# A change to a kernel

A Trainium2 kernel in raw Bass. Each change is traced through the code before it is run; then its result is given, and at the end why.

## The inputs

The reference program's inputs, by name, type and shape:

~~~text
L0_attn_x: float32 [2, 1024, 128]
L0_attn_Wq: float32 [128, 128]
L0_attn_bq: float32 [128]
L0_attn_Wk: float32 [128, 128]
L0_attn_bk: float32 [128]
L0_attn_Wv: float32 [128, 128]
L0_attn_bv: float32 [128]
L0_attn_Wm: float32 [128, 128]
L0_attn_bm: float32 [128]
L0_ffn_Wg: float32 [16, 128]
L0_ffn_We_gate: float32 [16, 64, 128]
L0_ffn_We_up: float32 [16, 64, 128]
L0_ffn_We_down: float32 [16, 128, 64]
L0_ffn_Ws_gate: float32 [256, 128]
L0_ffn_Ws_up: float32 [256, 128]
L0_ffn_Ws_down: float32 [128, 256]
L0_ffn_Wsg: float32 [1, 128]
~~~

## The kernel

This version passes the check below. Parts that the changes do not touch are left out, as marked.

~~~python
import concourse.bass as bass
from concourse import mybir
from contextlib import ExitStack
F32 = mybir.dt.float32
F32R = mybir.dt.float32r
BF16 = mybir.dt.bfloat16
U32 = mybir.dt.uint32
ALU = mybir.AluOpType
ACT = mybir.ActivationFunctionType
AX = mybir.AxisListType
P = 128
D = 128
B, S = 2, 1024
T = B * S
NT = T // P
CH = 512
TC = CH // P
NCH = T // CH
E, MH, SH = 16, 64, 256
EH = E * MH + SH
NF = EH // P
NR = E + 1
H, HS = 16, 8
SCALE = HS ** -0.5
NQ = 4
HQ = H // NQ
TB = S // P
CB = S // CH
PRODUCTS = [(0, 0), (0, 1), (1, 0), (1, 1), (0, 2), (2, 0)]
GROUP = P // 2
PAIRS = HQ // 2
ROWS = len(PRODUCTS) * HS
SHIFT = ROWS
VC = HS + 1
EPS = 1e-5
STORES = 2 * len(PRODUCTS)
BIG = -1e30
BOTH = -1
DIAGONAL = [(i, p) for i in range(TC) for p in ([BOTH] if 2 * (i + 1) * P <= CH else range(PAIRS))]
HALF0 = [(0, p, i, 0) for i, p in DIAGONAL]
HALF1 = [t for i in range(TC) for t in [(1, p, i, 1) for i1, p in DIAGONAL if i1 == i] + [(1, p, i, 0) for p in range(PAIRS)]]
OLD = 2
TURNS = HALF0[:OLD] + ["max1"] + HALF0[OLD:] + HALF1[:1] + ["max0"] + HALF1[1:]
NTURN = len(TURNS)
UNITS = [(cc, j) for cc in range(CB) for j in range(TC * (cc + 1))]
NU = len(UNITS)
NN = B * NQ
def unit_shape(cc, j):
    q0 = max(CH * cc, P * j)
    return q0, CH * (cc + 1) - q0, P * j >= CH * cc
def turn_no(N, k):
    if N == NN:
        return NN * NTURN - 1
    return N * NTURN + k - (1 if N or k > OLD else 0)
TURNS_AT = {(0, 0): (0,), (0, 2): (1,), (1, 1): (2,), (1, 2): (3,), (1, 3): (4,), (3, 0): (5,), (3, 1): (6,),
            (4, 1): (7,), (4, 3): (8, 9), (5, 1): (10,), (5, 3): (11,), (6, 2): (12,), (6, 3): (13,), (7, 1): (14,),
            (7, 2): (15,), (8, 0): (16,), (8, 1): (17,), (8, 3): (18,), (9, 2): (19,), (9, 3): (20,), (11, 1): (21,)}
VALUES_AT = {(0, 2): 10, (1, 0): 11, (3, 1): 0, (4, 1): 1, (5, 0): 2, (5, 3): 3, (6, 2): 4, (7, 1): 5, (8, 0): 6,
             (9, 0): 7, (10, 0): 8, (11, 1): 9}
EARLY = TURNS.index("max0")
NPB = 4
NSTACK = 6
G_BANK, U_BANKS, C_BANK, EXTRA_BANK, Y_BANK, FRONT_BANK, SIDE_BANK = 0, (1, 2), 3, 4, 6, 5, 7
O_BANK, A_BANKS, ST_BANKS = 0, ((1, 2), (3, 4)), (5, 6, 7)
LAST_EXTRA_BANK = 4
SPREAD_BANKS = (1, 2, 3)
PROJ_BANKS = (1, 2, 3)
FRONT_BANK2 = 3
EARLY_KS = [k for k in range(EARLY) if k != OLD]
EARLY_TURNS = len(EARLY_KS)
EARLY_BANKS = (4, 5)
def tiles_of(u):
    if 2 * unit_shape(*UNITS[u])[1] <= CH:
        return [range(PAIRS), range(PAIRS, HQ)]
    return [(0,), (2,), (1,), (3,)]
TILES = [(u, x, heads) for u in range(NU) for x, heads in enumerate(tiles_of(u))]
NTILE = len(TILES)
FIRST_TILE = [[v for v, x, heads in TILES].index(u) for u in range(NU)]
def tile_no(U, x):
    return U // NU * NTILE + FIRST_TILE[U % NU] + x
NLAST = tile_no((NN - 1) * NU + 2, 0)
def early_at():
    places = [(2, 0), (3, 0), (4, 0), (5, 0), (6, 0), (7, 0), (8, 0)]
    return dict(zip((((NCH - 1, f), half) for f, half in places), EARLY_KS, strict=True))
EARLY_AT = early_at()
OUT_TURNS = {(0, 0): (2, 0), (0, 2): (2, 2), (0, 8): (3, 0), (1, 0): (3, 2)}
OUT_NORMS = {(0, 1): (2, 0), (0, 3): (2, 2), (0, 9): (3, 0), (1, 1): (3, 2)}
OUT_BACK = {(0, 4): 2, (1, 2): 3}
OUT_COPY = {(0, 5): 2, (1, 3): 3}
OUT_PROJECT = {(0, 6): 2, (1, 4): 3}
OUT_ADD = {(0, 7): 2, (1, 5): 3}
SECOND_Y = {(CB, 0): 0, (CB, 4): 1, (NCH - 1, 4): 2}
def first_lag(use, c):
    return 1 if use == 0 and c == 0 else 0
SPREAD = (2, 3)
SPREAD_USES = (1,)
PIECES = ((0, 1), (1, 2), (2, 4), (4, 8))
def spread(use, c):
    return use in SPREAD_USES and c in SPREAD
def piece_of(f):
    return next(i for i, (lo, hi) in enumerate(PIECES) if lo <= f < hi)
def u_bank(use, g):
    if spread(use, g // NF):
        return SPREAD_BANKS[(g - SPREAD[0] * NF) % len(SPREAD_BANKS)]
    return U_BANKS[g % NF % 2]
def g_bank(use, g):
    first = SPREAD[0] * NF + (2 if use == 0 else 0)
    extra_free = use in SPREAD_USES and g >= first and (use == 1 or g // NF == SPREAD[0])
    return EXTRA_BANK if extra_free and g % 2 == 0 else G_BANK
def stats_block(use, c):
    return 9 if not spread(use, c + 2) else 6 if use == 0 and c == 0 else 7
def c_bank(use, g):
    extra_free = g // NF < CB if use == 0 else g // NF >= CB
    return EXTRA_BANK if extra_free and g % 2 else C_BANK
def st_bank(i):
    if i < NLAST:
        return ST_BANKS[i % len(ST_BANKS)]
    place = (i - NLAST) % st_ring(i)
    return st_bank(NLAST - len(ST_BANKS) + place - 1) if place else LAST_EXTRA_BANK
def st_ring(i):
    return len(ST_BANKS) + (i >= NLAST)
def banks_of(a):
    return EARLY_BANKS if a < EARLY_TURNS else A_BANKS[a % len(A_BANKS)]
def turns_before(a):
    return a if a < EARLY_TURNS else max(EARLY_TURNS, a - len(A_BANKS) + 1)
def macaron(nc, x_in, w_gate, w_up, w_down, w_route, Wq, bq, Wk, bk, Wv, bv, Wm, bm, out):
    ctx = ExitStack()
    with ctx:
        def sb(name, shape, dt=F32):
            return ctx.enter_context(nc.sbuf_tensor(name, shape, dt))
        def sem(name):
            return ctx.enter_context(nc.semaphore(name))
        x = sb("x", [P, NT, D])
        wgh = sb("wgh", [P, NF, P], F32R)
        wgl = sb("wgl", [P, NF, P], F32R)
        wuh = sb("wuh", [P, NF, P], F32R)
        wul = sb("wul", [P, NF, P], F32R)
        wrh = sb("wrh", [P, NR], F32R)
        wrl = sb("wrl", [P, NR], F32R)
        wdh = sb("wdh", [P, NF, D], F32R)
        wdl = sb("wdl", [P, NF, D], F32R)
        wq = sb("wq", [P, P])
        wk = sb("wk", [P, P])
        wv = sb("wv", [P, P])
        wm = sb("wm", [P, P])
        bqk = sb("bqk", [P, 2])
        bqs = sb("bqs", [P, 1])
        bvc = sb("bvc", [P, 1])
        bmb = sb("bmb", [P, P])
        ident = sb("ident", [P, P])
        identb = sb("identb", [P, P], BF16)
        sel = sb("sel", [P, NF, P], BF16)
        iota_e = sb("iota_e", [P, E])
        neg_half = sb("neg_half", [P, TC])
        table_probe = sb("table_probe", [P, TC])
        mask = sb("mask", [P, P], BF16)
        eye2 = sb("eye2", [P, 2, P], BF16)
        mask2 = sb("mask2", [P, 2, P], BF16)
        st = sb("st", [P, 2, TC, 6])
        mv = sb("mv", [P, 2, TC, 2])
        ve = sb("ve", [P, 2, TC])
        rstd = sb("rstd", [P, 2, TC])
        nmean = sb("nmean", [P, 2, TC])
        shift = sb("shift", [P, 2, TC])
        xn = sb("xn", [P, 2, TC, D])
        xTh = sb("xTh", [P, 2, CH], F32R)
        xTl = sb("xTl", [P, 2, CH], F32R)
        xTa = sb("xTa", [P, CH])
        lgT = sb("lgT", [NR, CH])
        lg = sb("lg", [P, TC, NR])
        mx8 = sb("mx8", [P, TC, 8])
        ix8 = sb("ix8", [P, TC, 8], U32)
        ixf = sb("ixf", [P, TC, 2])
        dz = sb("dz", [P, 2, TC])
        th = sb("th", [P, 2, TC])
        rw = sb("rw", [P, 3, TC])
        e1 = sb("e1", [P, TC, E])
        e2 = sb("e2", [P, TC, E])
        cf = sb("cf", [P, TC, NR])
        cr = sb("cr", [P, TC, NR])
        cp = sb("cp", [P, TC, 3, NR], BF16)
        cT = sb("cT", [P, 2, CH], BF16)
        Qs = sb("Qs", [P, NSTACK, CB, PAIRS, CH], BF16)
        Ks = sb("Ks", [P, NSTACK, CB, PAIRS, CH], BF16)
        pads = sb("pads", [B * CB * NQ * 2, 2, CH], BF16)
        Vs = sb("Vs", [P, B, TB, H, VC])
        mmx = sb("mmx", [P, 2, 2, HQ, TC])
        m2 = sb("m2", [P, 2, HQ, TC, 2])
        srow = sb("srow", [HQ * TC, 2, 2, P], BF16)
        oT = sb("oT", [P, B, NQ, S])
        rec = sb("rec", [P, TC, H])
        at, atT = xn[:, 1, :, :], xTa
        pr = sb("pr", [P, NPB, HQ, CH])
        hh = sb("hh", [P, 2, CH], F32R)
        hl = sb("hl", [P, 2, CH], F32R)
        hid = pr[:].rearrange("p b h t -> p (b h) t")
        sg, su, hid_h, yT = hid[:, 0:2, :], hid[:, 2:5, :], hid[:, 5:7, :], hid[:, 7, :]
        TAIL = NCH * NF - 2
        stacks4 = [v[:, 0:4].rearrange("p s c h t -> p (s c h t)").bitcast(F32).rearrange("p (f t) -> p f t", t=CH) for v in (Qs, Ks)]
        stacks2 = [v[:, 4:6].rearrange("p s c h t -> p (s c h t)").bitcast(F32).rearrange("p (f t) -> p f t", t=CH) for v in (Qs, Ks)]
        def c_tiles(use, c, lo, hi):
            if lo == NF - 2:
                return hid[:, 2 + c - SPREAD[0], :].unsqueeze(1)
            if use == 1:
                return stacks4[c - SPREAD[0]][:, lo:hi, :]
            if c == SPREAD[0]:
                return hid[:, 8 + lo:8 + hi, :]
            return stacks2[lo // 4][:, lo % 4:(hi - 1) % 4 + 1, :]
        def hidden(use, g):
            return hid[:, 8, :] if use == 1 and g == TAIL + 1 else hid_h[:, g % 2, :]
        spare0 = oT[:, 0, :, :].rearrange("p n t -> p (n t)")
        wg_in = spare0[:, 0:EH].rearrange("p (f q) -> p f q", q=P)
        wu_in = spare0[:, EH:2 * EH].rearrange("p (f q) -> p f q", q=P)
        wd_in = spare0[:, 2 * EH:3 * EH].rearrange("p (f d) -> p f d", d=D)
        wr_in = spare0[:, 3 * EH:3 * EH + NR]
        spare = [oT[:, b, :, :].rearrange("p n t -> p (n t)") for b in range(2)]
        qf = [v[:, 0:2 * CH].rearrange("p (s t) -> p s t", s=2) for v in spare]
        qr = [v[:, 2 * CH:4 * CH].rearrange("p (s t) -> p s t", s=2) for v in spare]
        qp = [v[:, 4 * CH:7 * CH].bitcast(BF16).rearrange("p (s a t) -> p s a t", s=2, a=3) for v in spare]
        ps = ctx.enter_context(nc.psum_tensor("ps", [P, 8, CH], F32))
        rows = nc.dram_tensor("rows", [2, B, CB, NQ, 2, GROUP, PAIRS, CH], BF16, kind="Internal").ap()
        cd = nc.dram_tensor("cd", [2, NCH, NR, CH], F32, kind="Internal").ap()
        out_v = out.rearrange("(n p) d -> p n d", p=P)
        x_first_loaded = sem("x_first_loaded")
        x_rest_loaded = sem("x_rest_loaded")
        wr_loaded = sem("wr_loaded")
        wg_loaded, wu_loaded, wd_loaded = sem("wg_loaded"), sem("wu_loaded"), sem("wd_loaded")
        high_parts = sem("high_parts")
        wrl_ready = sem("wrl_ready")
        low_parts = sem("low_parts")
        wdl_ready = sem("wdl_ready")
        attn_w_loaded = sem("attn_w_loaded")
        const_step = sem("const_step")
        neg_half_done = sem("neg_half_done")
        sel_copied = sem("sel_copied")
        ident_done, iota_done, sel_done = sem("ident_done"), sem("iota_done"), sem("sel_done")
        pads_done = sem("pads_done")
        cT_zeroed = sem("cT_zeroed")
        pads_loaded = sem("pads_loaded")
        vpads_done = sem("vpads_done")
        mask_done = sem("mask_done")
        vstep = sem("vstep")
        out_stored = sem("out_stored")
        hl_tail_ready = sem("hl_tail_ready")
        yT_half_ready, yb_half_psum, y_half_added = sem("yT_half_ready"), sem("yb_half_psum"), sem("y_half_added")
        FFN_SEMS = ("ve_ready", "pow_done", "shift_ready", "xn_ready", "xT_psum", "xTh_ready", "xTl_ready", "lgT_psum", "lgT_ready",
                    "lg_psum", "lg_read", "dz_ready", "th_ready", "cp_ready", "cT_psum", "cT_ready",
                    "g_psum", "u_psum", "c_psum", "sg_ready", "su_done", "h_ready", "hh_ready", "hl_ready",
                    "h_used",
                    "yT_ready", "yb_psum", "y_added")
        ffn_sems = [{n: sem(f"{n}{k}") for n in FFN_SEMS} for k in range(2)]
        c_stored = [sem(f"c_stored{k}") for k in range(2)]
        c_spread = [[[sem(f"c_spread{k}{c}{i}") for i in range(len(PIECES) + 1)] for c in SPREAD] for k in range(2)]
        bqs_ready = sem("bqs_ready")
        ve2_ready, pow2_done, xn2_ready = sem("ve2_ready"), sem("pow2_done"), sem("xn2_ready")
        shift2_ready = sem("shift2_ready")
        xTa_psum, xTa_ready = sem("xTa_psum"), sem("xTa_ready")
        qk_psum, v_psum = sem("qk_psum"), sem("v_psum")
        qf_ready, part0_ready = sem("qf_ready"), sem("part0_ready")
        rest_ready = sem("rest_ready")
        part1_ready, part2_ready = sem("part1_ready"), sem("part2_ready")
        v_ready = sem("v_ready")
        parts_stored = [sem(f"parts_stored{k}") for k in range(NCH)]
        stack_loaded = [[sem(f"stack_loaded{c}{n}") for n in range(NQ)] for c in range(CB)]
        pieces_loaded = sem("pieces_loaded")
        shift_loaded = [sem(f"shift_loaded{h}") for h in range(2)]
        a_psum, a_done, max1_ready = sem("a_psum"), sem("a_done"), sem("max1_ready")
        st_psum, exp_done, p_masked, pv_done = sem("st_psum"), sem("exp_done"), sem("p_masked"), sem("pv_done")
        o_ready = sem("o_ready")
        ot_psum, at_done = sem("ot_psum"), sem("at_done")
        atT_psum, atT_ready = sem("atT_psum"), sem("atT_ready")
        mo_psum, xa_added = sem("mo_psum"), sem("xa_added")
        blk = ctx.enter_context(nc.Block())
        def ge(eng, s, v):
            if v > 0:
                eng.wait_ge(s, v)
        def xs(c):
            return x[:, c * TC:(c + 1) * TC, :]
        @blk.sync
        def _(sp):
            x_v = x_in.rearrange("(n p) d -> p n d", p=P)
            sp.dma_start(x[:, 0:TC, :], x_v[:, 0:TC, :]).then_inc(x_first_loaded, 16)
            sp.dma_start(wr_in, w_route).then_inc(wr_loaded, 16)
            sp.dma_start(wg_in, w_gate.rearrange("d (f p) -> d f p", p=P)).then_inc(wg_loaded, 16)
            sp.dma_start(wu_in, w_up.rearrange("d (f p) -> d f p", p=P)).then_inc(wu_loaded, 16)
            sp.dma_start(wd_in, w_down.rearrange("(f p) d -> p f d", p=P)).then_inc(wd_loaded, 16)
            sp.dma_start(x[:, TC:, :], x_v[:, TC:, :]).then_inc(x_rest_loaded, 16)
            for w, src in ((wq, Wq), (wk, Wk), (wv, Wv), (wm, Wm)):
                sp.dma_start(w[:], src).then_inc(attn_w_loaded, 16)
            sp.dma_start(bqk[:, 0:1], bq.rearrange("(p a) -> p a", a=1)).then_inc(attn_w_loaded, 16)
            sp.dma_start(bqk[:, 1:2], bk.rearrange("(p a) -> p a", a=1)).then_inc(attn_w_loaded, 16)
            sp.dma_start(bvc[:], bv.rearrange("(p a) -> p a", a=1)).then_inc(attn_w_loaded, 16)
            sp.dma_start(bmb[:], bm.rearrange("(a p) -> a p", a=1).broadcast_to([P, P])).then_inc(attn_w_loaded, 16)
            sp.wait_ge(sel_done, 1)
            for part in range(1, 3):
                sp.dma_start(sel[part * NR:(part + 1) * NR, :, :], sel[0:NR, :, :]).then_inc(sel_copied, 16)
            sp.wait_ge(pads_done, 1)
            for w in range(2):
                sp.dma_start(rows[w, :, :, :, :, ROWS:, :, :].rearrange("b c n g r p t -> (b c n g) (r p) t"),
                             pads[:, w, :].unsqueeze(1).broadcast_to([B * CB * NQ * 2, PAIRS * (GROUP - ROWS), CH]))\
                    .then_inc(pads_loaded, 16)
            sp.wait_ge(mask_done, 1)
            for src, dst in ((identb, eye2), (mask, mask2)):
                for g in range(2):
                    sp.dma_start(dst[g * GROUP:(g + 1) * GROUP, 0, :], src[0:GROUP, :]).then_inc(pieces_loaded, 16)
                    sp.dma_start(dst[g * GROUP:(g + 1) * GROUP, 1, :], src[GROUP:P, :]).then_inc(pieces_loaded, 16)
            def store_parts(k):
                sp.wait_ge(part2_ready, k + 1)
                for w in range(2):
                    for x, product in enumerate(PRODUCTS):
                        sp.dma_start(rows[w, k // CB, k % CB, :, :, x * HS:(x + 1) * HS, :, :]
                                     .rearrange("n g d p t -> (n g) (d p) t"),
                                     qp[k % 2][:, w, product[w], :]).then_inc(parts_stored[k], 16)
            def load_stack(b, n, chunks):
                for c in chunks:
                    for w, stack in enumerate((Qs, Ks)):
                        sp.dma_start(stack[:, (b * NQ + n) % NSTACK, c, :, :].rearrange("r p t -> r (p t)"),
                                     rows[w, b, c, n, :, :, :, :].rearrange("g r p t -> (g r) (p t)"))\
                            .then_inc(stack_loaded[c][n], 16)
            def load_shift(N, half):
                sp.wait_ge(a_done, (turn_no(N, TURNS.index("max0")) if half == 0 else turn_no(N + 1, OLD)) + 1)
                for part in range(2):
                    sp.dma_start(Qs[SHIFT + part:P:GROUP, N % NSTACK, half, :, :].rearrange("g p t -> g (p t)"),
                                 srow[:, half, part, :]).then_inc(shift_loaded[half], 16)
            def spread_weights(use, c):
                sp.wait_ge(ffn_sems[use]["cT_ready"], c + 1)
                sp.dma_start(cd[use, c, :, :], lgT[:]).then_inc(c_stored[use], 16)
                sp.wait_ge(c_stored[use], (c - SPREAD[0] + 1) * 16)
                for i, (lo, hi) in enumerate(PIECES):
                    for half in range(2):
                        sp.dma_start(c_tiles(use, c, lo, hi)[half * MH:(half + 1) * MH, :, :].rearrange("p f t -> p (f t)"),
                                     cd[use, c, half * (NF - 2) + lo:half * (NF - 2) + hi, :].rearrange("f t -> (f t)")
                                     .unsqueeze(0).broadcast_to([MH, (hi - lo) * CH])).then_inc(c_spread[use][c - SPREAD[0]][i], 16)
                sp.wait_ge(ffn_sems[use]["h_ready"], SPREAD[0] * NF)
                sp.dma_start(c_tiles(use, c, NF - 2, NF - 1).rearrange("p f t -> p (f t)"),
                             cd[use, c, E:E + 1, :].broadcast_to([P, CH])).then_inc(c_spread[use][c - SPREAD[0]][len(PIECES)], 16)
            store_parts(0)
            sp.wait_ge(pads_loaded, 2 * 16)
            sp.wait_ge(parts_stored[0], STORES * 16)
            load_stack(0, 0, (0,))
            store_parts(1)
            sp.wait_ge(parts_stored[1], STORES * 16)
            load_stack(0, 0, (1,))
            for n in range(1, NQ):
                load_stack(0, n, range(CB))
            load_shift(0, 0)
            store_parts(CB)
            load_shift(0, 1)
            store_parts(CB + 1)
            for N in range(NN):
                if N:
                    load_shift(N, 1)
                if N + 1 < NN:
                    load_shift(N + 1, 0)
                if N == 0:
                    for k in range(CB, NCH):
                        sp.wait_ge(parts_stored[k], STORES * 16)
                elif N <= NQ:
                    load_stack(1, N - 1, range(CB))
            spread_weights(1, 2)
            for c in range(NCH - 1):
                if c == NCH - 2:
                    spread_weights(1, 3)
                sp.wait_ge(ffn_sems[1]["y_added"], c + 1)
                sp.dma_start(out_v[:, c * TC:(c + 1) * TC, :], xs(c)).then_inc(out_stored, 16)
            sp.wait_ge(y_half_added, 1)
            sp.dma_start(out_v[:, NT - TC:NT - TC // 2, :], x[:, NT - TC:NT - TC // 2, :]).then_inc(out_stored, 16)
            sp.wait_ge(ffn_sems[1]["y_added"], NCH)
            sp.dma_start(out_v[:, NT - TC // 2:, :], x[:, NT - TC // 2:, :]).then_inc(out_stored, 16)
            sp.wait_ge(out_stored, (NCH + 1) * 16)
        @blk.gpsimd
        def _(pool):
            done = [0]
            def step(ins):
                done[0] += 1
                ins.then_inc(const_step, 1)
                pool.wait_ge(const_step, done[0])
            def inv_sqrt(k, n, ready, done, shifted):
                pool.wait_ge(ready, n + 1)
                pool.tensor_tensor(rstd[:, k, :], ve[:, k, :], neg_half[:], ALU.pow).then_inc(done, 1)
                pool.wait_ge(done, n + 1)
                pool.tensor_tensor(shift[:, k, :], nmean[:, k, :], rstd[:, k, :], ALU.mult).then_inc(shifted, 1)
            def front(s, c):
                inv_sqrt(0, c, s["ve_ready"], s["pow_done"], s["shift_ready"])
            def side(c):
                inv_sqrt(1, c, ve2_ready, pow2_done, shift2_ready)
            pool.memset(neg_half[:], -0.5).then_inc(neg_half_done, 1)
            step(pool.memset(ident[:], 0.0))
            pool.affine_select(out=ident[:], in_=ident[:], compare_op=ALU.not_equal, fill=1.0, base=0,
                               pattern=[[-1, P]], channel_multiplier=1).then_inc(ident_done, 1)
            step(pool.memset(sel[:], 0.0))
            pool.affine_select(out=sel[0:NR, 0:E * MH // P, :].rearrange("r f (s m) -> r f s m", m=MH),
                               in_=sel[0:NR, 0:E * MH // P, :].rearrange("r f (s m) -> r f s m", m=MH),
                               compare_op=ALU.not_equal, fill=1.0, base=0,
                               pattern=[[-1, E * MH // P], [-E * MH // P, P // MH], [0, MH]], channel_multiplier=1)
            step(pool.affine_select(out=sel[0:NR, E * MH // P:NF, :], in_=sel[0:NR, E * MH // P:NF, :],
                                    compare_op=ALU.not_equal, fill=1.0, base=-E, pattern=[[0, SH // P], [0, P]],
                                    channel_multiplier=1))
            pool.tensor_copy(identb[:], ident[:]).then_inc(sel_done, 1)
            s = ffn_sems[0]
            front(s, 0)
            pool.iota(iota_e[:], pattern=[[1, E]], base=0, channel_multiplier=0, allow_small_or_imprecise_dtypes=True)\
                .then_inc(iota_done, 1)
            pool.memset(pads[:, 0, :], 0.0)
            pool.memset(pads[:, 1, :], 1.0).then_inc(pads_done, 1)
            pool.memset(cT[:], 0.0).then_inc(cT_zeroed, 1)
            def low_h(s, g):
                if g < 0:
                    return
                pool.wait_ge(s["hh_ready"], g + 1)
                pool.tensor_tensor(hl[:, g % 2, :], hidden(ffn_sems.index(s), g), hh[:, g % 2, :].bitcast(F32), ALU.subtract)\
                    .then_inc(s["hl_ready"], 1)
            def rest(k):
                pool.wait_ge(part0_ready, 2 * k + 2)
                pool.tensor_tensor(qr[k % 2], qf[k % 2], qp[k % 2][:, :, 0, :], ALU.subtract).then_inc(rest_ready, 1)
            def part2(k):
                pool.wait_ge(part1_ready, k + 1)
                pool.tensor_tensor(qp[k % 2][:, :, 2, :], qr[k % 2], qp[k % 2][:, :, 1, :], ALU.subtract).then_inc(part2_ready, 1)
            for c in range(NCH):
                for f in range(NF):
                    if c and f == 5:
                        side(c - 1)
                    low_h(s, c * NF + f - 2)
                    if f == 0 and c + 1 < NCH and not spread(0, c + 1):
                        front(s, c + 1)
                    if f == 8 and spread(0, c + 2):
                        front(s, c + 2)
                    if c == 0 and f == 3:
                        pool.memset(Vs[:], 1.0).then_inc(vpads_done, 1)
                    if c == 0 and f == 6:
                        step(pool.memset(mask[:], 0.0))
                        pool.affine_select(out=mask[:], in_=mask[:], compare_op=ALU.is_ge, fill=BIG, base=0,
                                           pattern=[[-1, P]], channel_multiplier=1).then_inc(mask_done, 1)
            low_h(s, NCH * NF - 2)
            low_h(s, NCH * NF - 1)
            rest(NCH - 2)
            part2(NCH - 2)
            side(NCH - 1)
            rest(NCH - 1)
            part2(NCH - 1)
            for U in range(NN * NU):
                cc, j = UNITS[U % NU]
                if unit_shape(cc, j)[2]:
                    pool.wait_ge(exp_done, tile_no(U + 1, 0))
                    v = pr[:, U % NPB, :, 0:P]
                    pool.affine_select(out=v, in_=v, compare_op=ALU.is_ge, fill=0.0, base=0,
                                       pattern=[[0, HQ], [1, P]], channel_multiplier=-1).then_inc(p_masked, 1)
                if U == (NN - 1) * NU + 4:
                    front(ffn_sems[1], 0)
            s = ffn_sems[1]
            for c in range(NCH):
                for f in range(NF):
                    if f == 0 and c + 1 < NCH and not spread(1, c + 1):
                        front(s, c + 1)
                    if f == 8 and spread(1, c + 2):
                        front(s, c + 2)
                    low_h(s, c * NF + f - 2)
            low_h(s, NCH * NF - 1)
        @blk.scalar
        def _(act):
            def normalise_x(k, c, shifted, turned, xn_ready):
                act.wait_ge(shifted, c + 1)
                ge(act, turned, c)
                for t in range(TC):
                    ins = act.activation(xn[:, k, t, :], x[:, c * TC + t, :], ACT.Identity, bias=shift[:, k, t:t + 1],
                                         scale=rstd[:, k, t:t + 1])
                ins.then_inc(xn_ready, 1)
            class Ffn:
                def __init__(self, s):
                    self.s, self.use = s, ffn_sems.index(s)
                def silu(self, c, f):
                    s, g = self.s, c * NF + f
                    act.wait_ge(s["g_psum"], g + 1)
                    ge(act, s["su_done"], g - 1)
                    act.activation(sg[:, f % 2, :], ps[:, g_bank(self.use, g), :], ACT.Silu).then_inc(s["sg_ready"], 1)
                def norm(self, c):
                    normalise_x(0, c, self.s["shift_ready"], self.s["xT_psum"], self.s["xn_ready"])
                def evac_xT(self, c, bank=FRONT_BANK):
                    act.wait_ge(self.s["xT_psum"], c + 1)
                    act.activation(xTh[:, c % 2, :], ps[:, bank, :], ACT.Copy).then_inc(self.s["xTh_ready"], 1)
                def evac_lgT(self, c, bank=FRONT_BANK):
                    act.wait_ge(self.s["lgT_psum"], c + 1)
                    if spread(self.use, c - 1):
                        act.wait_ge(c_stored[self.use], (c - SPREAD[0]) * 16)
                    elif self.use == 1 and c == 0 and spread(0, NCH - 1):
                        act.wait_ge(c_stored[0], len(SPREAD) * 16)
                    act.activation(lgT[:], ps[0:NR, bank, :], ACT.Copy).then_inc(self.s["lgT_ready"], 1)
                def tanh(self, c):
                    act.wait_ge(self.s["dz_ready"], c + 1)
                    act.activation(th[:], dz[:], ACT.Tanh, scale=0.5).then_inc(self.s["th_ready"], 1)
                def evac_cT(self, c, bank=FRONT_BANK):
                    act.wait_ge(self.s["cT_psum"], c + 1)
                    if self.use == 0 and c < 2:
                        act.wait_ge(cT_zeroed, 1)
                    act.activation(cT[0:3 * NR, c % 2, :], ps[0:3 * NR, bank, 0:CH // 2].bitcast(BF16), ACT.Copy)\
                        .then_inc(self.s["cT_ready"], 1)
                def evac_c(self, c):
                    act.wait_ge(self.s["cT_psum"], c + 1)
                    act.activation(lgT[:], ps[0:NR, FRONT_BANK, :], ACT.Copy).then_inc(self.s["cT_ready"], 1)
                def high_h(self, g):
                    if g < 0:
                        return
                    act.wait_ge(self.s["h_ready"], g + 1)
                    ge(act, self.s["h_used"], g - 1)
                    act.activation(hh[:, g % 2, :], hidden(self.use, g), ACT.Copy).then_inc(self.s["hh_ready"], 1)
                def evac_y(self, c):
                    act.wait_ge(self.s["h_used"], (c + 1) * NF)
                    ge(act, self.s["yb_psum"], c)
                    if self.use == 1 and c == NCH - 1:
                        half = CH // 2
                        act.activation(yT[:, 0:half], ps[:, Y_BANK, 0:half], ACT.Copy).then_inc(self.s["yT_ready"], 1)
                        act.activation(yT[:, half:], ps[:, Y_BANK, half:], ACT.Copy).then_inc(yT_half_ready, 1)
                    else:
                        act.activation(yT, ps[:, Y_BANK, :], ACT.Copy).then_inc(self.s["yT_ready"], 1)
                def run(self, before, after, weights_out=False):
                    for c in range(NCH):
                        for f in range(NF):
                            lag = first_lag(self.use, c)
                            if c and f == 3:
                                self.evac_y(c - 1)
                            early = spread(self.use, c + 1)
                            if c + 1 < NCH:
                                if f == (1 if early else 3 + lag):
                                    self.evac_xT(c + 1)
                                if f == (3 if early else 5 + lag):
                                    self.evac_lgT(c + 1)
                            if early and f == 8:
                                self.evac_c(c + 1)
                            if weights_out and c == 1 and early and f == 0:
                                self.evac_cT(c)
                            before(c, f)
                            if c or f:
                                self.silu(c, f)
                            if f == 1 + lag and not spread(self.use, c) and (c == 0 or not early) and (c or not weights_out):
                                self.evac_cT(c)
                            if f == 1 and c and early and not weights_out and not spread(self.use, c):
                                self.evac_cT(c, SIDE_BANK)
                            self.high_h(c * NF + f - 2)
                            if f == 1 + lag and c + 1 < NCH and not early:
                                self.norm(c + 1)
                            after(c, f)
# ... lines 542 to 548 left out
            def norm_a(k):
                normalise_x(1, k, shift2_ready, xTa_psum, xn2_ready)
            def evac_xTa(k, bank=SIDE_BANK):
                act.wait_ge(xTa_psum, k + 1)
                ge(act, v_psum, k)
                act.activation(xTa[:], ps[:, bank, :], ACT.Copy).then_inc(xTa_ready, 1)
            def evac_qk(k, s):
                if k == 0 and s == 0:
                    act.wait_ge(attn_w_loaded, 8 * 16)
                    act.mul(bqs[:], bqk[:, 0:1], SCALE).then_inc(bqs_ready, 1)
                    act.wait_ge(bqs_ready, 1)
                act.wait_ge(qk_psum, 2 * k + s + 1)
                ge(act, part2_ready, k - 1)
                bias, scale = (bqs[:, 0:1], SCALE) if s == 0 else (bqk[:, 1:2], 1.0)
                act.activation(qf[k % 2][:, s, :], ps[:, SIDE_BANK, :], ACT.Identity, bias=bias, scale=scale).then_inc(qf_ready, 1)
            def evac_v(k):
                act.wait_ge(v_psum, k + 1)
                j = (k % CB) * TC
                if k == 0:
                    act.wait_ge(vpads_done, 1)
                act.activation(Vs[:, k // CB, j:j + TC, :, 0:HS],
                               ps[:, SIDE_BANK, :].rearrange("p (t h d) -> p t h d", h=H, d=HS), ACT.Copy).then_inc(v_ready, 1)
            def part0(k, s):
                act.wait_ge(qf_ready, 2 * k + s + 1)
                if k >= 2:
                    act.wait_ge(parts_stored[k - 2], STORES * 16)
                act.activation(qp[k % 2][:, s, 0, :], qf[k % 2][:, s, :], ACT.Copy).then_inc(part0_ready, 1)
            def part1(k):
                act.wait_ge(rest_ready, k + 1)
                act.activation(qp[k % 2][:, :, 1, :], qr[k % 2], ACT.Copy).then_inc(part1_ready, 1)
            def side0(c, f):
                if c >= 1:
                    if f == 6:
                        norm_a(c - 1)
                    if f == 7:
                        evac_xTa(c - 1)
                    if f == 8:
                        evac_qk(c - 1, 0)
                    if f == 9:
                        evac_qk(c - 1, 1)
                if c >= 2 and f == 0:
                    evac_v(c - 2)
            def side0_after(c, f):
                if c >= 1:
                    if f == 8:
                        part0(c - 1, 0)
                    if f == 9:
                        part0(c - 1, 1)
                if c >= 2 and f == 1:
                    part1(c - 2)
            def evac_o(K):
                N, cc = K // 2, K % 2
                act.wait_ge(pv_done, N * NU + (TC if cc == 0 else NU))
                if K % (2 * NQ) == 0:
                    act.wait_ge(parts_stored[CB + K // (2 * NQ)], STORES * 16)
                act.activation(oT[:, N // NQ, N % NQ, cc * CH:(cc + 1) * CH], ps[:, O_BANK, :], ACT.Copy)\
                    .then_inc(o_ready, 1)
            def evac_atT(k, bank):
                act.wait_ge(atT_psum, k + 1)
                ge(act, mo_psum, k)
                act.activation(atT[:], ps[:, bank, :], ACT.Identity, bias=bvc[:, 0:1]).then_inc(atT_ready, 1)
            def side1(c, f):
                if (c, f) in OUT_COPY:
                    evac_atT(OUT_COPY[c, f], SIDE_BANK)
            def high(w, src, loaded):
                act.wait_ge(loaded, 16)
                act.activation(w, src, ACT.Copy).then_inc(high_parts, 1)
            def load_table(function):
                act.activation(table_probe[:], neg_half[:], function)
            first = Ffn(ffn_sems[0])
            act.wait_ge(neg_half_done, 1)
            load_table(ACT.Silu)
            high(wrh[:], wr_in, wr_loaded)
            first.norm(0)
            high(wgh[:], wg_in, wg_loaded)
            first.evac_xT(0)
            high(wuh[:], wu_in, wu_loaded)
            high(wdh[:], wd_in, wd_loaded)
            first.evac_lgT(0)
            first.silu(0, 0)
            first.tanh(0)
            first.run(side0, side0_after)
            load_table(ACT.Exp)
            evac_v(NCH - 2)
# ... lines 633 to 675 left out
        def _(pe):
            class Ffn:
                def __init__(self, s):
                    self.s, self.use = s, ffn_sems.index(s)
                def product(self, dst, high, low, c):
                    pe.matmul(dst, high, xTh[:, c % 2, :], start=True, stop=False)
                    pe.matmul(dst, high, xTl[:, c % 2, :], start=False, stop=False)
                    return pe.matmul(dst, low, xTh[:, c % 2, :], start=False, stop=True)
                def turn_x(self, c, bank=FRONT_BANK):
                    pe.wait_ge(self.s["xn_ready"], c + 1)
                    for t in range(TC):
                        ins = pe.transpose(ps[:, bank, t * P:(t + 1) * P], xn[:, 0, t, :], ident[:])
                    ins.then_inc(self.s["xT_psum"], 1)
                def logits(self, c, bank=FRONT_BANK):
                    pe.wait_ge(self.s["xTl_ready"], c + 1)
                    self.product(ps[0:NR, bank, :], wrh[:], wrl[:], c).then_inc(self.s["lgT_psum"], 1)
                def turn_logits(self, c, bank=FRONT_BANK):
                    pe.wait_ge(self.s["lgT_ready"], c + 1)
                    for t in range(TC):
                        ins = pe.transpose(ps[:, bank, t * NR:(t + 1) * NR], lgT[:, t * P:(t + 1) * P], ident[0:NR, 0:NR])
                    ins.then_inc(self.s["lg_psum"], 1)
                def turn_weights(self, c, bank=FRONT_BANK):
                    pe.wait_ge(self.s["cp_ready"], c + 1)
                    if self.use == 0 and c == 0:
                        pe.wait_ge(sel_done, 1)
                    for t in range(TC):
                        ins = pe.transpose(ps[0:3 * NR, bank, 0:CH // 2].bitcast(BF16)[:, t * P:(t + 1) * P],
                                           cp[:, t, :, :].rearrange("p a r -> p (a r)"), identb[:])
                    ins.then_inc(self.s["cT_psum"], 1)
                def turn_c(self, c):
                    pe.wait_ge(self.s["cp_ready"], c + 1)
                    for t in range(TC):
                        ins = pe.transpose(ps[0:NR, FRONT_BANK, t * P:(t + 1) * P], cf[:, t, :], ident[:])
                    ins.then_inc(self.s["cT_psum"], 1)
                def up(self, c, f, between=lambda: None):
                    s, g = self.s, c * NF + f
                    ge(pe, s["sg_ready"], g if g_bank(self.use, g) == g_bank(self.use, g - 1) else g - 1)
                    self.product(ps[:, g_bank(self.use, g), :], wgh[:, f, :], wgl[:, f, :], c).then_inc(s["g_psum"], 1)
                    between()
                    if spread(self.use, c) and g - SPREAD[0] * NF >= len(U_BANKS):
                        pe.wait_ge(s["h_ready"], g - 2)
                    else:
                        ge(pe, s["su_done"], g - 1)
                    self.product(ps[:, u_bank(self.use, g), :], wuh[:, f, :], wul[:, f, :], c).then_inc(s["u_psum"], 1)
                def weights(self, g):
                    if g < 0 or spread(self.use, g // NF):
                        return
                    s, (c, f) = self.s, divmod(g, NF)
                    if f == 0:
                        pe.wait_ge(s["cT_ready"], c + 1)
                    if self.use == 0 and g == 0:
                        pe.wait_ge(sel_copied, 2 * 16)
                    ge(pe, s["h_ready"], g if c_bank(self.use, g) == c_bank(self.use, g - 1) else g - 1)
                    pe.matmul(ps[:, c_bank(self.use, g), :], sel[:, f, :], cT[:, c % 2, :], start=True, stop=True)\
                        .then_inc(s["c_psum"], 1)
# ... lines 731 to 747 left out
                def turn_y(self, c, bank=SIDE_BANK):
                    pe.wait_ge(self.s["yT_ready"], c + 1)
                    for t in range(TC):
                        ins = pe.transpose(ps[:, bank, t * P:(t + 1) * P], yT[:, t * P:(t + 1) * P], ident[:])
                    ins.then_inc(self.s["yb_psum"], 1)
                def run(self, early, after, weights_turned=False):
# ... lines 754 to 785 left out
                    for g in range(NCH * NF - 3, NCH * NF):
                        self.down(g)
                        after(NCH, g - NCH * NF)
            first, second = Ffn(ffn_sems[0]), Ffn(ffn_sems[1])
            def turn_xa(k, bank=SIDE_BANK):
                pe.wait_ge(xn2_ready, k + 1)
                for t in range(TC):
                    ins = pe.transpose(ps[:, bank, t * P:(t + 1) * P], xn[:, 1, t, :], ident[:])
                ins.then_inc(xTa_psum, 1)
            def project_qk(k, s):
                if s == 0:
                    pe.wait_ge(xTa_ready, k + 1)
                    if k == 0:
                        pe.wait_ge(attn_w_loaded, 8 * 16)
                else:
                    pe.wait_ge(qf_ready, 2 * k + 1)
                pe.matmul(ps[:, SIDE_BANK, :], (wq, wk)[s][:], xTa[:], start=True, stop=True).then_inc(qk_psum, 1)
            def project_v(k):
                pe.wait_ge(qf_ready, 2 * k + 2)
                for t in range(TC):
                    ins = pe.matmul(ps[:, SIDE_BANK, t * P:(t + 1) * P], xTa[:, t * P:(t + 1) * P], wv[:],
                                    start=True, stop=True)
                ins.then_inc(v_psum, 1)
            def side0(c, f):
                if c == NCH:
                    if f == -3:
                        pe.wait_ge(first.s["h_ready"], NCH * NF)
                        a_turn(0, EARLY)
                        a_turn(0, EARLY + 1)
# ... lines 815 to 817 left out
                if c >= 1:
                    if f == 3:
                        ge(pe, v_ready, c - 1)
                        first.turn_y(c - 1)
                    if f == 6:
                        turn_xa(c - 1)
# ... lines 824 to 869 left out
            def early(c, f, half):
                if ((c, f), half) in EARLY_AT:
                    a_turn(0, EARLY_AT[(c, f), half])
# ... lines 873 to 901 left out
            def turn_o(k, i, bank):
                for n in range(NQ):
                    t0 = (k % CB) * CH + i * P
                    ins = pe.transpose(ps[:, bank, n * P:(n + 1) * P], oT[:, k // CB, n, t0:t0 + P], ident[:])
                ins.then_inc(ot_psum, 1)
            def turn_at(k, bank):
                pe.wait_ge(at_done, (k + 1) * TC)
                for t in range(TC):
                    ins = pe.transpose(ps[:, bank, t * P:(t + 1) * P], at[:, t, :], ident[:])
                ins.then_inc(atT_psum, 1)
            def project_out(k, bank):
                pe.wait_ge(atT_ready, k + 1)
                for t in range(TC):
                    ins = pe.matmul(ps[:, bank, t * P:(t + 1) * P], atT[:, t * P:(t + 1) * P], wm[:], start=True, stop=True)
                ins.then_inc(mo_psum, 1)
# ... lines 917 to 936 left out
            pe.wait_ge(ident_done, 1)
            first.turn_x(0)
            pe.wait_ge(wrl_ready, 1)
            first.logits(0)
            first.turn_logits(0)
            pe.wait_ge(low_parts, 1)
            first.up(0, 0, lambda: pe.wait_ge(low_parts, 2))
            first.run(early, side0)
            first.turn_y(NCH - 1, FRONT_BANK)
            for k in range(EARLY + 4, NTURN):
                a_turn(0, k)
# ... lines 948 to 1005 left out
        def _(dve):
            steps = [0]
            def step(ins):
                steps[0] += 1
                ins.then_inc(vstep, 1)
                dve.wait_ge(vstep, steps[0])
            def statistics(k, c, ready, normalised):
                ge(dve, normalised, c)
                for t in range(TC):
                    ins = dve.bn_stats(st[:, k, t, :], x[:, c * TC + t, :])
                step(ins)
                for t in range(TC):
                    ins = dve.bn_aggr(mv[:, k, t, :], st[:, k, t, :])
                step(ins)
                dve.tensor_scalar(nmean[:, k, :], mv[:, k, :, 0], -1.0, None, ALU.mult)
                dve.tensor_scalar(ve[:, k, :], mv[:, k, :, 1], EPS, None, ALU.add).then_inc(ready, 1)
            class Ffn:
                def __init__(self, s):
                    self.s, self.use = s, ffn_sems.index(s)
                def stats(self, c):
                    statistics(0, c, self.s["ve_ready"], self.s["xn_ready"])
                def low_xT(self, c, bank=FRONT_BANK):
                    dve.wait_ge(self.s["xTh_ready"], c + 1)
                    dve.tensor_tensor(xTl[:, c % 2, :], ps[:, bank, :], xTh[:, c % 2, :].bitcast(F32), ALU.subtract)\
                        .then_inc(self.s["xTl_ready"], 1)
                def route(self, c, bank=FRONT_BANK):
                    s = self.s
                    dve.wait_ge(s["lg_psum"], c + 1)
                    dve.tensor_copy(lg[:], ps[:, bank, 0:TC * NR].rearrange("p (t r) -> p t r", r=NR)).then_inc(s["lg_read"], 1)
                    dve.wait_ge(s["lg_read"], c + 1)
                    for t in range(TC):
                        ins = dve.max(mx8[:, t, :], lg[:, t, 0:E])
                    step(ins)
                    dve.tensor_tensor(dz[:, 0, :], mx8[:, :, 1], mx8[:, :, 0], ALU.subtract)
                    dve.tensor_copy(dz[:, 1, :], lg[:, :, E]).then_inc(s["dz_ready"], 1)
                def experts(self, c):
                    for t in range(TC):
                        ins = dve.max_index(ix8[:, t, :], mx8[:, t, :], lg[:, t, 0:E])
                    step(ins)
                    step(dve.tensor_copy(ixf[:], ix8[:, :, 0:2]))
                    numbers = iota_e[:].unsqueeze(1).broadcast_to([P, TC, E])
                    dve.tensor_tensor(e1[:], numbers, ixf[:, :, 0:1].broadcast_to([P, TC, E]), ALU.is_equal)
                    step(dve.tensor_tensor(e2[:], numbers, ixf[:, :, 1:2].broadcast_to([P, TC, E]), ALU.is_equal))
# ... lines 1049 to 1068 left out
                def times_u(self, g):
                    s, f = self.s, g % NF
                    dve.wait_ge(s["sg_ready"], g + 1)
                    dve.wait_ge(s["u_psum"], g + 1)
                    if spread(self.use, g // NF):
                        u = ps[:, u_bank(self.use, g), :]
                        dve.tensor_tensor(u, u, sg[:, f % 2, :], ALU.mult).then_inc(s["su_done"], 1)
                        return
                    ge(dve, s["h_ready"], g - 2)
                    dve.tensor_tensor(su[:, g % 3, :], ps[:, U_BANKS[f % 2], :], sg[:, f % 2, :], ALU.mult).then_inc(s["su_done"], 1)
                def times_c(self, g):
# ... lines 1080 to 1085 left out
                    if spread(self.use, g // NF):
                        c = g // NF
                        lo = min(f, NF - 2)
                        if f < NF - 2:
                            dve.wait_ge(c_spread[self.use][c - SPREAD[0]][piece_of(f)], 2 * 16)
                        else:
                            dve.wait_ge(c_spread[self.use][c - SPREAD[0]][len(PIECES)], 16)
                        dve.tensor_tensor(hidden(self.use, g), ps[:, u_bank(self.use, g), :], c_tiles(self.use, c, lo, lo + 1)[:, 0, :],
                                          ALU.mult).then_inc(s["h_ready"], 1)
# ... lines 1095 to 1097 left out
                def add_y(self, c, bank=SIDE_BANK):
                    dve.wait_ge(self.s["yb_psum"], c + 1)
                    dve.tensor_tensor(xs(c), ps[:, bank, :].rearrange("p (t d) -> p t d", d=D), xs(c), ALU.add)\
                        .then_inc(self.s["y_added"], 1)
                def run(self, early, after):
# ... lines 1103 to 1129 left out
                    self.times_c(NCH * NF - 1)
            first, second = Ffn(ffn_sems[0]), Ffn(ffn_sems[1])
            def stats_a(k):
                dve.wait_ge(first.s["y_added"], k + 1)
                statistics(1, k, ve2_ready, xn2_ready)
            def rest(k):
                dve.wait_ge(part0_ready, 2 * k + 2)
                dve.tensor_tensor(qr[k % 2], qf[k % 2], qp[k % 2][:, :, 0, :], ALU.subtract).then_inc(rest_ready, 1)
            def part2(k):
                dve.wait_ge(part1_ready, k + 1)
                dve.tensor_tensor(qp[k % 2][:, :, 2, :], qr[k % 2], qp[k % 2][:, :, 1, :], ALU.subtract).then_inc(part2_ready, 1)
            def side0(c, f):
                if c >= 1:
                    if f == 4:
                        first.add_y(c - 1)
                        stats_a(c - 1)
                if c >= 2:
                    if f == 0:
                        rest(c - 2)
                    if f == 2:
                        part2(c - 2)
            def early(c, f, half):
                if ((c, f), half) in EARLY_AT:
                    a_turn(0, EARLY_AT[(c, f), half])
# ... lines 1154 to 1177 left out
            def normalise(k, i, bank):
                dve.wait_ge(ot_psum, k * TC + i + 1)
                heads = ps[:, bank, :].rearrange("p (h v) -> p h v", v=32)
                step(dve.reciprocal(rec[:, i, :], heads[:, :, HS]))
                if i == 0:
                    ge(dve, atT_psum, k)
                dve.tensor_tensor(at[:, i, :].rearrange("p (h d) -> p h d", d=HS), heads[:, :, 0:HS],
                                  rec[:, i, :].unsqueeze(2).broadcast_to([P, H, HS]), ALU.mult).then_inc(at_done, 1)
            def add_out(k, bank):
                dve.wait_ge(mo_psum, k + 1)
                dve.tensor_tensor(xs(k), ps[:, bank, :].rearrange("p (t d) -> p t d", d=D), xs(k), ALU.add).then_inc(xa_added, 1)
            def side1(c, f):
                if (c, f) in OUT_NORMS:
                    k, i = OUT_NORMS[c, f]
                    normalise(k, i, SIDE_BANK)
                    normalise(k, i + 1, EXTRA_BANK)
                if (c, f) in OUT_ADD:
                    add_out(OUT_ADD[c, f], SIDE_BANK)
                    dve.wait_ge(xa_added, OUT_ADD[c, f] + 1)
                if (c, f - 1) in SECOND_Y:
                    second.add_y(SECOND_Y[c, f - 1])
            def low(n, w, src, high):
                dve.wait_ge(high_parts, n)
                dve.tensor_tensor(w, src, high.bitcast(F32), ALU.subtract).then_inc(low_parts, 1)
            dve.wait_ge(x_first_loaded, 16)
            first.stats(0)
            dve.wait_ge(high_parts, 1)
            dve.tensor_tensor(wrl[:], wr_in, wrh[:].bitcast(F32), ALU.subtract).then_inc(wrl_ready, 1)
            first.low_xT(0)
            low(2, wgl[:], wg_in, wgh[:])
            low(3, wul[:], wu_in, wuh[:])
            dve.wait_ge(high_parts, 4)
            dve.tensor_tensor(wdl[:], wd_in, wdh[:].bitcast(F32), ALU.subtract).then_inc(wdl_ready, 1)
            dve.wait_ge(iota_done, 1)
            first.route(0)
            first.experts(0)
            first.times_u(0)
            first.weigh(0)
            first.run(early, side0)
            for k in range(EARLY, NTURN):
                a_turn(0, k)
                if k == EARLY + 4:
                    first.add_y(NCH - 1, FRONT_BANK)
                    stats_a(NCH - 1)
            for N in range(1, NN):
# ... lines 1223 to 1253 left out
_OUT = ("out_dram", (B, S, D))
def kernel(**inputs):
# ... lines 1256 to 1275 left out
    args = [nc.dram_tensor(n, v.shape, mybir.dt.from_np(v.dtype), kind="ExternalInput").ap() for n, v in arrays.items()]
    args.append(nc.dram_tensor(_OUT[0], (T, D), F32, kind="ExternalOutput").ap())
# ... lines 1278 to 1281 left out
~~~

## The check

Each version is built for the chip and then run in the instruction-level simulator with its race detector on. The run must end, and the outputs must be finite and agree with the reference within bounds. A version can fail by a data race, a semaphore race, a deadlock, NaN or inf, wrong values, a read of memory that it has not written, or a refusal by the build. The simulator fills memory that was never written with NaN and refuses most reads of bytes that still belong to an earlier tile.

## Change 1, to the kernel above

~~~diff
--- before.py
+++ after.py
@@ -93,7 +93,7 @@
 def first_lag(use, c):
     return 1 if use == 0 and c == 0 else 0
 SPREAD = (2, 3)
-SPREAD_USES = (1,)
+SPREAD_USES = (0, 1)
 PIECES = ((0, 1), (1, 2), (2, 4), (4, 8))
 def spread(use, c):
     return use in SPREAD_USES and c in SPREAD
@@ -334,10 +334,12 @@
                 sp.wait_ge(ffn_sems[use]["h_ready"], SPREAD[0] * NF)
                 sp.dma_start(c_tiles(use, c, NF - 2, NF - 1).rearrange("p f t -> p (f t)"),
                              cd[use, c, E:E + 1, :].broadcast_to([P, CH])).then_inc(c_spread[use][c - SPREAD[0]][len(PIECES)], 16)
+            spread_weights(0, 2)
             store_parts(0)
             sp.wait_ge(pads_loaded, 2 * 16)
             sp.wait_ge(parts_stored[0], STORES * 16)
             load_stack(0, 0, (0,))
+            spread_weights(0, 3)
             store_parts(1)
             sp.wait_ge(parts_stored[1], STORES * 16)
             load_stack(0, 0, (1,))
~~~

### Trace

1. Diff, in order.
   - `SPREAD_USES` goes from `(1,)` to `(0, 1)`. `spread(0, 2)` and `spread(0, 3)` become true, which alters `u_bank`, `g_bank`, `stats_block`, the `evac_*` schedules, `weights`, `times_u`, `times_c` and `front`.
   - `spread_weights(0, 2)` is added on sync before `store_parts(0)`. It touches `cd[0]`, `c_stored[0]`, `c_spread[0][0]` and `hid`.
   - `spread_weights(0, 3)` is added after `load_stack(0, 0, (0,))`. It touches `c_spread[0][1]`, `Qs`/`Ks` slots 4 and 5, and `hid[:, 3]`.

2. Tile shapes. NF = 10, so pieces cover f = 0..7 and one tile serves f = 8, 9.
   - For c = 2, `hid[:, 8 + lo:8 + hi, :]` is slots 8..15 of 16.
   - For c = 3, `stacks2` views 2·2·2·512 BF16 as 4 F32 tiles per stack. Piece (4, 8) gives `lo // 4 = 1` and slice 0:4.
   - `sel` gives half s of tile f expert f + 8s, matching `half * (NF - 2) + lo`. Bounds hold.

3. Do the new writes hit live bytes?
   - Slots 8..15 lie outside sg (0:2), su (2:5), hid_h (5:7) and yT (7).
   - `hid[:, 2]` and `hid[:, 3]` are su slots. Their DMA follows `h_ready >= 20`, when g = 0..19 are multiplied, and spread chunks return before writing `su`.
   - Stack slots 4 and 5 are next filled by `load_stack(1, 0)` at N = 1 and `load_stack(1, 1)` at N = 2, the first behind `load_shift(2, 0)` and its late `a_done` count.
   - `pr` is reused by scores after PE passes `wait_ge(first.s["h_ready"], NCH * NF)`. These overlaps close.

4. `lgT` now carries logits and weights.
   - `evac_c(2)` at (1, 8) makes cT_ready 3; sync stores `cd[0, 2]`.
   - `evac_lgT(3)` at (2, 3) waits `c_stored[0] >= 16`. `evac_c(3)` at (2, 8) makes cT_ready 4.
   - Use 1's first `evac_lgT` waits 32. Reads of `cd` follow full counts of 16 and 32, as the Trainium skill's DMA page requires for landed data.
   - Each expert piece has its own semaphore: two DMAs, 32 awaited. The shared tile has one, 16 awaited. No partial count is used.

5. Can sync block in a cycle?
   - `spread_weights(0, 2)` needs cT_ready 3 from c = 1 and h_ready 20; neither depends on later stores.
   - `store_parts(0)` needs `part2(0)` at (2, 2).
   - `spread_weights(0, 3)` needs cT_ready 4, from c = 2.
   - `store_parts(1)` needs `part2(1)` at (3, 2), before the early turn at (3, 8) that touches query chunk 1.
   - Of the stores, ACT `part0(2, 0)` at (3, 8) waits only for `parts_stored[0]`. No cycle appears.

6. Front schedule. `front(1)` stays at (0, 0); pool runs `front(2)` at (0, 8) and `front(3)` at (1, 8). `stats(2)` moves to block 6, after `norm(1)` at ACT (0, 2). `statistics` waits xn_ready for c, so `nmean` and `ve` are not overwritten early. The early norm and transpose positions are partly left out. `evac_cT(1)` uses `SIDE_BANK`, leaving bank 5 to chunk 2.

7. U banks for c = 2: g = 20, 21, 22, 23 take 1, 2, 3, 1. At g = 22 PE waits h_ready 20, so bank 3's c from g = 18 is consumed. At g = 23 it waits 21, so u(20) has been multiplied. The last, g = 39, waits 37: bank SPREAD_BANKS[1] was last g = 36. Closed.

8. G banks: g = 22, 24, 26, 28 take bank 4. Bank 4 held c of g = 19, read by `times_c(19)`. `up(22)` waits only `sg_ready >= 21` before its G product; the h_ready 20 wait comes after `between()`. Is the read over? The printed count does not prove it: silu(20) needs only su_done 19. Intermediate PE work (`down`, logits of chunk 3 waiting `xTl_ready`) may order it, but `run` and `down` are left out. This stays open, not a shown fault. Afterwards g = 24 waits sg_ready 23, covering silu(22).

9. Early turns use banks 4 and 5 from (3, 2). `up(30)` returns to bank 0 and, with g_bank(29) also 0, waits sg_ready 30, so silu(28) has left bank 4. Bank 5 has no front after chunk 3's `evac_c`. Closed.

10. Operands: `times_u` writes F32 PSUM in place with one PSUM input, and `times_c` pairs PSUM with SBUF. Both are legal on VectorE. Its wait on su_done lies in omitted lines.

11. Weighing: storage, counts and queue order close. The riskiest access is G at g = 22 into bank 4; the `+ 2` in `g_bank` for use 0 delays that reuse, while its full ordering depends on unseen lines. A pass is the forecast, with a data race as the remaining risk.

Verdict before the run: it passes the check (chance of passing: 71 in 100).

### Result

The version failed with a data race.

~~~text
PsumBankConflict: PSUM bank conflict (core 0): PE WRITE(ps) and the earlier DVE READ(ps) both use PSUM bank 4, partitions 0-31, and nothing orders them: the earlier instruction is DVE instruction #167 and engine PE is only synchronized with DVE instructions through #165.
Prior Instruction I-6270 : DVE TensorTensor wait:S[c_psum0]>=20 out=[dt.float32@pr_set+3072:[[8192, 128], [1, 512]]] in=[dt.float32@ps_set+2048:[[4096, 128], [1, 512]], dt.float32@pr_set+1536:[[8192, 128], [1, 512]]] op=AluOpType.mult  update:S[h_ready0]++1
Current Instruction I-2547 :  PE Matmult wait:S[sg_ready0]>=21 out=[dt.float32@ps_set+2048:[[4096, 128], [1, 512]]] in=[dt.float32r@xTh_set:[[1024, 128], [1, 512]], dt.float32r@wgh_set+256:[[1280, 128], [1, 128]]] start_tensor_calc=True stop_tensor_calc=False tile_size=(128, 128) tile_position=(0, 0) 
~~~

## Trying a fix

Step 8 found this: `g_bank` moves G of g = 22 onto PSUM bank 4, and its `sg_ready0` >= 21 wait does not cover DVE #167, `times_c(19)`. PE must hold `h_ready0` >= 20 before this product; moving that wait ahead keeps the bank plan.

~~~diff
--- before.py
+++ after.py
@@ -713,4 +713,6 @@
                     s, g = self.s, c * NF + f
                     ge(pe, s["sg_ready"], g if g_bank(self.use, g) == g_bank(self.use, g - 1) else g - 1)
+                    if self.use == 0 and g == SPREAD[0] * NF + 2:
+                        pe.wait_ge(s["h_ready"], g - 2)
                     self.product(ps[:, g_bank(self.use, g), :], wgh[:, f, :], wgl[:, f, :], c).then_inc(s["g_psum"], 1)
                     between()
~~~

The twentieth `h_ready` increment belongs to `times_c(19)`, so it ends that bank 4 read before PE writes G of g = 22. The same wait already stood before the U product of g = 22, so a deadlock would need `times_c(19)` to depend on this G product, and no printed line makes it so. Later uses of bank 4 follow in PE order. The larger risk is a second fault in the left-out schedules of chunks 2 and 3 or the early turns. Chance of passing: 77 in 100.

The patched version passed the check.

The pass confirms that `h_ready` 20 ahead of the G product orders bank 4, and that neither a deadlock nor a second fault was hidden; the patched version was not run on a chip. It cures the fault and keeps the change whole. "moving that wait ahead" is inexact: the patch adds a wait, and the one before the U product stays, now redundant for g = 22.

## Why change 1 failed

The rule is bank ownership: PE may not write a PSUM bank while an unordered DVE read uses it. The Trainium skill's PSUM page says the same of each bank and quadrant.

Before the change `spread(0, c)` was false everywhere, so in use 0 `g_bank` gave bank 0 for every G product, and bank 4 took no G product there.

On a chip the skill page gives `PSUM_COLLISION` and wrong read data when the accesses overlap; a late read would get G instead of c (not run).

The trace in hindsight. Step 8 had the exact pair and the wait that comes too late. It then wrote "Intermediate PE work" that "may order it" and left the race open. Step 11 credited the `+ 2` in `g_bank` and forecast a pass.

What was assumed is that some earlier PE wait reached `h_ready` 20 or something after it. No printed line gave such a wait. `weights` returns for g = 20 and above. The close of PE `run`, `range(NCH * NF - 3, NCH * NF)`, leaves three `down` calls, so `down` likely trails by three; its place relative to `up(22)` is in left-out lines, and the message shows that nothing before the G product covered `times_c(19)`. The `+ 2` moves the reuse to g = 22, the first g whose own `up` waits on `h_ready`, but there the wait follows the G product. The patched version puts it in front.

To carry over. When a PSUM bank passes from one use to another, find the wait that covers the old reader, on its own semaphore or through a chain of waits that includes its completion, and check that it stands before the first new write in the writer's stream, not later in the same function.
